# A change to a kernel

A Trainium2 kernel in raw Bass. Each change is traced through the code before it is run; then its result is given, and at the end why.

## The inputs

From the reference program:

~~~python
kernel_name = 'mk_flamingo_gated_d1_seqx_r8_e16fd3'
~~~

The reference program's inputs, by name, type and shape:

~~~text
x: float32 [32, 64, 128]
ctx_1024: float32 [32, 64, 128]
g_xattn: float32 [1]
g_ffn: float32 [1]
L0_xattn_w_q: float32 [128, 128]
L0_xattn_w_k: float32 [128, 128]
L0_xattn_w_v: float32 [128, 128]
L0_xattn_w_o: float32 [128, 128]
L0_ffn_Wr: float32 [128, 8]
L0_ffn_Wg: float32 [8, 128, 64]
L0_ffn_Wu: float32 [8, 128, 64]
L0_ffn_Wd: float32 [8, 64, 128]
L0_ffn_Sg: float32 [128, 128]
L0_ffn_Su: float32 [128, 128]
L0_ffn_Sd: float32 [128, 128]
L0_ffn_expert_bias: float32 [8]
~~~

## The kernel

This version passes the check below. Parts that the changes do not touch are left out, as marked.

~~~python
from contextlib import ExitStack
import concourse.bass as bass
from concourse import mybir
F32 = mybir.dt.float32
F32R = mybir.dt.float32r
U32 = mybir.dt.uint32
ALU = mybir.AluOpType
ACT = mybir.ActivationFunctionType
AX = mybir.AxisListType
P = 128
SEQ = 64
SEQS = P // SEQ
HEADS, HD = 16, 8
PAIRS = HEADS // 2
QUADS = 4
SCALE = HD ** -0.5
EPS = 1e-5
EXPERTS, FE, FS = 8, 64, 128
F0 = 6 * FE
# ... lines 20 to 33 stand in the diff
    last = n_tiles - 1
    with ExitStack() as stack:
        def sbuf(name, shape, dt=F32):
            return stack.enter_context(nc.sbuf_tensor(name, shape, dt))
        def sem(name):
            return stack.enter_context(nc.semaphore(name))
        cst = sbuf("cst", [P, C_END])
        wa = sbuf("wa", [P, A_END])
        we = sbuf("we", [P, E_END])
        we_hi = sbuf("we_hi", [P, E_D], F32R)
        we_lo = sbuf("we_lo", [P, E_D], F32R)
        bias = sbuf("bias", [P, EXPERTS])
        g_in = sbuf("g_in", [P, 2])
        g_tanh = sbuf("g_tanh", [P, 2])
# ... lines 48 to 63 stand in the diff
        vx = sbuf("vx", [P, 2, SEQS * QUADS, 2, 48])
        row_max = sbuf("row_max", [P, HEADS])
        probs = sbuf("probs", [P, 2, HEADS, SEQ])
        pT = sbuf("pT", [P, PAIRS, P])
        rden = sbuf("rden", [P, P])
# ... lines 69 to 77 stand in the diff
        top = sbuf("top", [P, 8])
        top_at = sbuf("top_at", [P, 8], U32)
        top_atf = sbuf("top_atf", [P, 8])
        e21 = sbuf("e21", [P, 1])
        den2 = sbuf("den2", [P, 1])
        half_p = sbuf("half_p", [P, 2])
        pick = sbuf("pick", [P, 2, EXPERTS])
        rw = sbuf("rw", [P, EXPERTS + FS // FE])
        th = sbuf("th", [P, FALL])
# ... lines 87 to 89 left out
        hT = sbuf("hT", [P, CHUNKS, P])
        def bank(name):
            return stack.enter_context(nc.psum_tensor(name, [P, 512], F32))
        ps_s = stack.enter_context(nc.psum_tensor("ps_s", [P, HEADS, SEQ], F32))
        ps_t = [bank("ps_t0"), bank("ps_t1")]
# ... lines 95 to 112 stand in the diff
        shifted = [sem("shifted0"), sem("shifted1")]
        probs_ready = [sem("probs_ready0"), sem("probs_ready1")]
        pT_ready = [sem("pT_ready0"), sem("pT_ready1")]
        pT_copied = [sem("pT_copied0"), sem("pT_copied1")]
# ... lines 117 to 123 stand in the diff
        sg_done = [sem("sg_done0"), sem("sg_done1")]
        hu_ready = [sem("hu_ready0"), sem("hu_ready1")]
        hw_ready = [sem("hw_ready0"), sem("hw_ready1")]
        logits_done, top_done, top_ready, e21_ready = sem("logits_done"), sem("top_done"), sem("top_ready"), sem("e21_ready")
        den2_done, p1_done, p2_done = sem("den2_done"), sem("p1_done"), sem("p2_done")
        picked, rw_done = sem("picked"), sem("rw_done")
        hT_ready = [sem("hT_ready0"), sem("hT_ready1")]
        hT_copied = [sem("hT_copied0"), sem("hT_copied1")]
        y2_ready, out_ready = sem("y2_ready"), sem("out_ready")
# ... lines 133 to 143 left out
        def exists(t):
            return 0 <= t <= last
        def tile_of(array, t):
            return array[:, bass.ds(t, 1), :].rearrange("p o d -> p (o d)")
        part = [slice(0, F0), slice(F0, FALL)]
        g_cols = [slice(E_G0, E_G0 + F0), slice(E_G1, E_G1 + F1)]
        u_cols = [slice(E_U0, E_U0 + F0 + EXPERTS), slice(E_U1, E_U1 + F1)]
        width = [F0, F1]
        chunks = [range(F0 // P), range(F0 // P, CHUNKS)]
        s_banks = [ps_s[:, 8 * c:8 * c + 8, :].rearrange("p h k -> p (h k)") for c in range(2)]
        def scores_bank(c, k):
            if k == 1:
                return (ps_g, ps_u)[c][:].rearrange("p (h k) -> p h k", k=SEQ)
            return ps_s[:, 8 * c:8 * c + 8, :]
        def gu_banks(f, k):
            return s_banks if f == 1 and k == last else (ps_g, ps_u)
        def probs_bank(c, k):
            return s_banks[c] if k == last else ps_t[c][:]
        def den_bank(k):
            return s_banks[0][:, 0:P] if k == last else D
        def v_window(slot, b, pair):
# ... lines 165 to 170 stand in the diff
            if f == 0 or k >= last - 1:
                eng.wait_ge(rw_done, t + 1)
            if k == last:
                eng.wait_ge(hT_ready[f], t)
            eng.wait_ge(hu_ready[f], t + 1)
            e0, e1 = part[f].start // FE, part[f].stop // FE
            eng.tensor_tensor(hw[:, part[f]].rearrange("p (e f) -> p e f", f=FE),
                              hu[:, part[f]].rearrange("p (e f) -> p e f", f=FE),
                              rw[:, e0:e1].rearrange("p (e o) -> p e o", o=1).broadcast_to([P, e1 - e0, FE]),
                              ALU.mult).then_inc(hw_ready[f], 1)
        @block.sync
# ... lines 182 to 187 stand in the diff
                sp.dma_start(ctx[:, k % 2, :], ctxT[:, bass.ds(t * P, P)]).then_inc(ctx_in[k % 2], 16)
            def store(t, k):
# ... lines 190 to 200 stand in the diff
            def step(s, k):
                if exists(k + 2):
                    load_context(s + 2, k + 2)
                if exists(k - 4):
                    store(s - 4, k - 4)
            def ending():
                for t in range(last - 3, last + 1):
                    store(t, t)
            run_steps(sp, beginning, step, ending)
            sp.wait_ge(stored, 16 * n_tiles)
        @block.scalar
# ... lines 212 to 228 stand in the diff
                copy_probs(0, 0, 0)
                copy_probs(0, 0, 1)
# ... lines 231 to 240 stand in the diff
                if 1 <= k < 3:
                    act.wait_ge(km_ready, t)
                act.copy(kT[:], K).then_inc(kT_ready, 1)
            def copy_values(t, k):
                if k >= 2:
                    act.wait_ge(pv_ready, t - 1)
                for h2 in range(2):
                    rows = slice(SEQ * h2, SEQ * (h2 + 1))
                    v_copy = act.copy(vx[rows, k % 2, :, :, HD * h2:HD * (h2 + 1)],
# ... lines 250 to 258 stand in the diff
            def copy_second_norm(t, k):
# ... lines 260 to 267 stand in the diff
                act.wait_ge(top_done, t + 1)
                act.activation(e21[:], top[:, 0:1], ACT.Exp, bias=top[:, 1:2], scale=-1.0).then_inc(e21_ready, 1)
            def copy_products(t, k, f):
                act.wait_ge(hT_ready[f], t + 1)
                act.copy(hT[:, chunks[f][0]:chunks[f][-1] + 1, :],
                         ps_t[f][:, 0:len(chunks[f]) * P].rearrange("p (c t) -> p c t", t=P)).then_inc(hT_copied[f], 1)
            def step(s, k):
# ... lines 275 to 282 left out
                if exists(k + 1):
                    copy_queries_and_keys(s + 1, k + 1)
                if exists(k - 1):
                    copy_probs(s - 1, k - 1, 1)
                if exists(k - 2):
                    tanh(s - 2, k - 2, 0)
# ... lines 289 to 296 stand in the diff
                if exists(k - 2):
                    tanh(s - 2, k - 2, 1)
                if k == last:
                    copy_probs(k, k, 0)
# ... lines 301 to 316 left out
            run_steps(act, beginning, step, ending)
        @block.gpsimd
        def _(pool):
            def beginning():
# ... lines 321 to 346 stand in the diff
                mask = head_mask.rearrange("p (o j u) -> p o j u", o=1, u=1).broadcast_to([P, SEQS, 4, SEQ])
                pool.tensor_tensor(km[:, k % 2, :, :, :], keys, mask, ALU.mult).then_inc(km_ready, 1)
            def router_weights(t, k):
# ... lines 350 to 356 stand in the diff
                    pool.wait_ge(pows_ready, 1)
                pool.wait_ge(top_ready, t + 1)
                pool.tensor_copy(top_atf[:], top_at[:])
                pool.wait_ge(p1_done, t + 1)
                pool.tensor_tensor(half_p[:, 1:2], e21[:], half_p[:, 0:1], ALU.mult).then_inc(p2_done, 1)
                if in_register(t):
                    pool.wait_ge(pows_ready, 1)
                pool.wait_ge(p2_done, t + 1)
                for i in range(2):
                    pick_i = pool.tensor_scalar(pick[:, i, :], iota, top_atf[:, i:i + 1], half_p[:, i:i + 1],
                                                ALU.is_equal, ALU.mult)
                pick_i.then_inc(picked, 1)
# ... lines 369 to 382 stand in the diff
                    router_weights(s - 2, k - 2)
# ... lines 384 to 392 stand in the diff
                weigh(pool, last, last, 1)
            run_steps(pool, beginning, step, ending)
        @block.vector
        def _(dve):
# ... lines 397 to 441 stand in the diff
                heads = slice(8 * c, 8 * c + 8)
                dve.tensor_reduce(row_max[:, heads], scores_bank(c, k), AX.X, ALU.max).then_inc(max_done[c], 1)
            def shift(t, k, c):
                dve.wait_ge(max_done[c], t + 1)
                heads = slice(8 * c, 8 * c + 8)
                dve.tensor_tensor(probs[:, k % 2, heads, :], scores_bank(c, k),
                                  row_max[:, heads].rearrange("p (h o) -> p h o", o=1).broadcast_to([P, 8, SEQ]),
                                  ALU.subtract).then_inc(shifted[c], 1)
# ... lines 450 to 452 left out
            def attention_output(t, k):
                dve.wait_ge(pv_ready, t + 1)
                dve.wait_ge(rden_done, t + 1)
                dve.tensor_tensor(oT[:], O, rden[:], ALU.mult).then_inc(oT_ready, 1)
            def first_residual(t, k):
# ... lines 458 to 487 stand in the diff
                dve.max(top[:], logits[:]).then_inc(top_done, 1)
            def router_index(t, k):
                if k == last:
                    dve.wait_ge(rw_done, t)
                if in_register(t):
                    dve.wait_ge(gates_ready, 1)
                dve.wait_ge(top_done, t + 1)
                dve.max_index(top_at[:], top[:], logits[:]).then_inc(top_ready, 1)
            def gated(t, k, f):
                dve.wait_ge(th_ready[f], t + 1)
                dve.scalar_tensor_tensor(sg[:, part[f]], th[:, part[f]], 1.0, gu_banks(f, k)[0][:, 0:width[f]],
                                         ALU.add, ALU.mult).then_inc(sg_done[f], 1)
            def gated_up(t, k, f):
                if f == 1:
                    dve.wait_ge(u_ready[f], t + 1)
                if k == last:
                    dve.wait_ge(hw_ready[f], t)
                dve.wait_ge(sg_done[f], t + 1)
                dve.tensor_tensor(hu[:, part[f]], sg[:, part[f]], gu_banks(f, k)[1][:, 0:width[f]], ALU.mult) \
# ... lines 507 to 515 stand in the diff
                    first_residual(s - 2, k - 2)
                    second_stats(s - 2, k - 2)
                if exists(k - 3):
                    gated(s - 3, k - 3, 1)
                if exists(k - 2):
# ... lines 521 to 530 stand in the diff
                    maximum(s, k, 0)
                if exists(k - 2):
                    second_norm_rest(s - 2, k - 2)
                if exists(k):
                    maximum(s, k, 1)
                    shift(s, k, 0)
                if exists(k - 2):
                    router_top(s - 2, k - 2)
                if exists(k):
# ... lines 540 to 547 stand in the diff
                if exists(k - 2):
                    gated(s - 2, k - 2, 0)
# ... lines 550 to 577 stand in the diff
                for f in range(2):
                    gated(last, last, f)
                    gated_up(last, last, f)
                weigh(dve, last, last, 0)
                second_residual(t, t)
                second_residual(last, last)
            run_steps(dve, beginning, step, ending)
        @block.tensor
        def _(pe):
# ... lines 587 to 608 stand in the diff
                                       ctx[:, k % 2, SEQ * b:SEQ * (b + 1)], wa[:, A_V + SEQ * h2:A_V + SEQ * (h2 + 1)],
                                       start=True, stop=True, tile_position=(0, SEQ * h2))
                mm.then_inc(qkv_ready, 1)
            def scores(t, k, half):
# ... lines 613 to 619 stand in the diff
                    pe.wait_ge(s_half_done, t + 1)
                for b in range(SEQS):
                    for quad in (half, half + 2):
                        rows = slice(32 * quad, 32 * quad + 32)
                        cols = slice(SEQ * b, SEQ * (b + 1))
                        heads = slice(4 * (quad % 2), 4 * (quad % 2) + 4)
                        mm = pe.matmul(scores_bank(quad // 2, k)[cols, heads, :], qT[rows, k % 2, cols],
# ... lines 627 to 634 stand in the diff
                for i in range(4):
                    h = 8 * c + 2 * i
                    mm = pe.transpose(probs_bank(c, k)[:, P * i:P * (i + 1)],
                                      probs[:, k % 2, h:h + 2, :].rearrange("p h k -> p (h k)"), ident)
                mm.then_inc(pT_ready[c], 1)
            def denominators(t, k):
                pe.wait_ge(pT_copied[0], t + 1)
                pe.wait_ge(pT_copied[1], t + 1)
                for c in range(2):
                    for quad in range(QUADS):
                        mm = pe.matmul(den_bank(k)[32 * quad:32 * quad + 32, :], cst[:, C_ONES + 32 * c:C_ONES + 32 * (c + 1)],
                                       pT[:, 2 * quad + c, :], start=(c == 0), stop=(c == 1), tile_position=(0, 32 * quad))
                mm.then_inc(den_ready, 1)
            def weighted_values(t, k):
                if k < 4:
                    pe.wait_ge(vx_ready, t + 1)
                if k == last:
                    pe.wait_ge(x2l_ready, t)
                for b in range(SEQS):
                    cols = slice(SEQ * b, SEQ * (b + 1))
                    for c in range(2):
                        for quad in range(QUADS):
                            pair = 2 * quad + c
                            mm = pe.matmul(O[32 * quad:32 * quad + 32, cols], v_window(k % 2, b, pair), pT[:, pair, cols],
# ... lines 659 to 669 stand in the diff
                pe.matmul(out_cols, x2h[:], we_hi[:, cols], start=False, stop=False)
                pe.matmul(out_cols, x2l[:], we_hi[:, cols], start=False, stop=True).then_inc(ready, 1)
            def gate(t, k, f):
                if f == 1 and k < last:
                    pe.wait_ge(sg_done[0], t + 1)
                three_passes(gu_banks(f, k)[0], g_cols[f], g_ready[f])
# ... lines 676 to 682 stand in the diff
                elif k < last:
# ... lines 684 to 691 stand in the diff
                mm.then_inc(hT_ready[f], 1)
            def down(t, k, f):
                if f == 0:
                    if exists(k + 4):
                        pe.wait_ge(vx_ready, t + 5)
                    elif exists(k - 1):
                        pe.wait_ge(out_ready, t)
                pe.wait_ge(hT_copied[f], t + 1)
                for c in chunks[f]:
                    mm = pe.matmul(Y2, hT[:, c, :], we[:, E_D + P * c:E_D + P * (c + 1)],
                                   start=(c == 0), stop=(c == CHUNKS - 1))
                if f == 1:
                    mm.then_inc(y2_ready, 1)
# ... lines 705 to 732 stand in the diff
                if exists(k - 1):
                    probs_transposed(s - 1, k - 1, 0)
                if exists(k - 2):
                    second_norm_transposed(s - 2, k - 2)
# ... lines 737 to 741 left out
                    probs_transposed(s - 1, k - 1, 1)
                if exists(k - 2):
                    up(s - 2, k - 2, 0)
                    gate(s - 2, k - 2, 0)
# ... lines 746 to 753 stand in the diff
                    down(s - 3, k - 3, 0)
                if exists(k - 1):
                    output_projection(s - 1, k - 1)
                if exists(k - 2):
# ... lines 758 to 767 left out
            def ending():
                t = last - 1
                second_norm_transposed(t, t)
# ... lines 771 to 773 left out
                weighted_values(last, last)
                up(t, t, 0)
                gate(t, t, 0)
                down(t - 1, t - 1, 1)
                output_projection(last, last)
                keep_warm(4, ps_t[1])
                gate(t, t, 1)
                up(t, t, 1)
                keep_warm(3, ps_t[1])
                second_norm_transposed(last, last)
                keep_warm(2, ps_t[1])
                up(last, last, 0)
                gate(last, last, 0)
                gate(last, last, 1)
                up(last, last, 1)
                for f in range(2):
                    products_transposed(t, t, f)
                for f in range(2):
                    down(t, t, f)
                keep_warm(2, ps_t[0])
                for f in range(2):
                    products_transposed(last, last, f)
                keep_warm(1, ps_g)
# ... lines 797 to 799 left out
def kernel(x, ctx_1024, g_xattn, g_ffn, L0_xattn_w_q, L0_xattn_w_k, L0_xattn_w_v, L0_xattn_w_o, L0_ffn_Wr,
           L0_ffn_Wg, L0_ffn_Wu, L0_ffn_Wd, L0_ffn_Sg, L0_ffn_Su, L0_ffn_Sd, L0_ffn_expert_bias):
    import numpy as np
    import concourse.bacc as bacc
    from concourse.bass_utils import run_bass_kernel_spmd
    shape = x.shape
    rows = shape[0] * shape[1]
# ... lines 807 to 812 stand in the diff
        for d in range(HD):
            consts[r, C_ONES + 32 * c + 16 * c + HD * (r // SEQ) + d] = 1
    wv = np.asarray(L0_xattn_w_v).reshape(PAIRS, 2, HD, P).transpose(1, 0, 2, 3).reshape(P, P)
    w_attn = np.concatenate([np.asarray(L0_xattn_w_q).T, np.asarray(L0_xattn_w_k).T, wv.T, np.asarray(L0_xattn_w_o).T], axis=1)
    def features(w, shared):
        return np.concatenate([np.asarray(w).transpose(1, 0, 2).reshape(P, EXPERTS * FE), np.asarray(shared)], axis=1)
    wg, wu = features(L0_ffn_Wg, L0_ffn_Sg), features(L0_ffn_Wu, L0_ffn_Su)
    wd = np.concatenate([np.asarray(L0_ffn_Wd).reshape(EXPERTS * FE, P), np.asarray(L0_ffn_Sd)], axis=0)
    wd = wd.reshape(CHUNKS, P, P).transpose(1, 0, 2).reshape(P, CHUNKS * P)
# ... lines 822 to 827 stand in the diff
        "w_attn": w_attn,
        "w_ffn": w_ffn,
        "expert_bias": np.asarray(L0_ffn_expert_bias),
    }
    arrays = {k: np.ascontiguousarray(v) for k, v in arrays.items()}
    nc = bacc.Bacc("TRN2", target_bir_lowering=False, num_devices=1)
    args = [nc.dram_tensor(k, v.shape, mybir.dt.from_np(v.dtype), kind="ExternalInput").ap() for k, v in arrays.items()]
    out = nc.dram_tensor("out", (rows, P), F32, kind="ExternalOutput").ap()
    block_kernel(nc, *args, out)
    got = run_bass_kernel_spmd(nc, [arrays], core_ids=[0])
    return got.results[0]["out"].reshape(shape)
~~~

## The check

Each version is built for the chip and then run in the instruction-level simulator with its race detector on. The run must end, and the outputs must be finite and agree with the reference within bounds. A version can fail by a data race, a semaphore race, a deadlock, NaN or inf, wrong values, a read of memory that it has not written, or a refusal by the build. The simulator fills memory that was never written with NaN and refuses most reads of bytes that still belong to an earlier tile.

## Change 1, to the kernel above

~~~diff
--- before.py
+++ after.py
@@ -20,14 +20,14 @@
 F1 = 2 * FE + FS
 FALL = F0 + F1
 CHUNKS = FALL // P
-C_ID, C_MASK, C_IOTA, C_ONES, C_END = 0, 128, 132, 140, 204
+C_CENTRE, C_HALF, C_MASK, C_ID, C_IOTA, C_ONES, C_END = 0, 128, 256, 260, 388, 396, 460
 A_Q, A_K, A_V, A_O, A_END = 0, 128, 256, 384, 512
 E_G0, E_U0, E_R = 0, F0, 2 * F0
 E_G1 = E_R + EXPERTS
 E_U1 = E_G1 + F1
 E_D = E_U1 + F1
 E_END = E_D + CHUNKS * P
-def block_kernel(nc, x, ctxT, gates, consts, w_attn, w_ffn, expert_bias, out):
+def block_kernel(nc, x, xT, ctxT, gates, consts, w_attn, w_ffn, expert_bias, out):
     n_tiles = x.shape[0] // P
     x_tiles = x.rearrange("(t p) d -> p t d", p=P)
     out_tiles = out.rearrange("(t p) d -> t p d", p=P)
@@ -48,16 +48,18 @@
         zeros = sbuf("zeros", [P, P])
         pows = sbuf("pows", [P, 3])
         ident = cst[:, C_ID:C_ID + P]
+        centre = cst[:, C_CENTRE:C_CENTRE + P]
+        half_centre = cst[:, C_HALF:C_HALF + P]
         head_mask = cst[:, C_MASK:C_MASK + 4]
         iota = cst[:, C_IOTA:C_IOTA + EXPERTS]
         x_all = sbuf("x_all", [P, n_tiles, P])
+        xT_all = sbuf("xT_all", [P, n_tiles, P])
+        wq = sbuf("wq", [P, P])
         ctx = sbuf("ctx", [P, 2, P])
         st1 = sbuf("st1", [P, 6])
         mv1 = sbuf("mv1", [P, 2])
         ve1 = sbuf("ve1", [P, 1])
-        rstd1 = sbuf("rstd1", [P, 1])
-        xln = sbuf("xln", [P, 2, P])
-        xlnT = sbuf("xlnT", [P, P])
+        rstd1 = sbuf("rstd1", [P, n_tiles])
         qT = sbuf("qT", [P, 2, P])
         kT = sbuf("kT", [P, P])
         km = sbuf("km", [P, 2, SEQS, 4, SEQ])
@@ -69,9 +71,9 @@
         oT = sbuf("oT", [P, P])
         st2 = sbuf("st2", [P, 6])
         mv2 = sbuf("mv2", [P, 2])
-        ve2 = sbuf("ve2", [P, 1])
-        rstd2 = sbuf("rstd2", [P, 1])
-        x2ln = sbuf("x2ln", [P, P])
+        ve2 = sbuf("ve2", [P, 2])
+        rstd2 = sbuf("rstd2", [P, 2])
+        x1 = sbuf("x1", [P, 2, P])
         x2h = sbuf("x2h", [P, P], F32R)
         x2l = sbuf("x2l", [P, P], F32R)
         logits = sbuf("logits", [P, EXPERTS])
@@ -95,18 +97,19 @@
         ps_g, ps_u, ps_qkv, ps_o = bank("ps_g"), bank("ps_u"), bank("ps_qkv"), bank("ps_o")
         Q, K, V, Y2 = (ps_qkv[:, P * i:P * (i + 1)] for i in range(4))
         O, X2T, Y1 = (ps_o[:, P * i:P * (i + 1)] for i in range(3))
-        XT = ps_t[0][:, 3 * P:4 * P]
+        WQ = ps_o[:, 3 * P:4 * P]
         D = ps_t[1][:, 0:P]
         consts_in, attn_in, ffn_in, small_in = sem("consts_in"), sem("attn_in"), sem("ffn_in"), sem("small_in")
         x_in = [sem("x_in0"), sem("x_in1"), sem("x_in2")]
+        xT_in = [sem("xT_in0"), sem("xT_in1"), sem("xT_in2")]
         ctx_in = [sem("ctx_in0"), sem("ctx_in1")]
         stored = sem("stored")
         zeros_set = sem("zeros_set")
+        wq_centred, wq_ready, we_centred = sem("wq_centred"), sem("wq_ready"), sem("we_centred")
         we_hi_ready, we_lo_ready = sem("we_hi_ready"), sem("we_lo_ready")
-        pows_ready, vx_zeroed, rw_half, gates_ready = sem("pows_ready"), sem("vx_zeroed"), sem("rw_half"), sem("gates_ready")
+        pows_ready, vx_zeroed, gates_ready = sem("pows_ready"), sem("vx_zeroed"), sem("gates_ready")
         st1_done, mv1_ready, ve1_done, rstd1_ready = sem("st1_done"), sem("mv1_ready"), sem("ve1_done"), sem("rstd1_ready")
-        xln_ready = sem("xln_ready")
-        xT_ready, xlnT_ready, qkv_ready = sem("xT_ready"), sem("xlnT_ready"), sem("qkv_ready")
+        qkv_ready = sem("qkv_ready")
         kT_ready, vx_ready, km_ready = sem("kT_ready"), sem("vx_ready"), sem("km_ready")
         s_half_done, scores_ready = sem("s_half_done"), sem("scores_ready")
         max_done = [sem("max_done0"), sem("max_done1")]
@@ -117,7 +120,7 @@
         den_ready, rden_done, pv_ready = sem("den_ready"), sem("rden_done"), sem("pv_ready")
         oT_ready, y1_ready, x1_done = sem("oT_ready"), sem("y1_ready"), sem("x1_done")
         st2_done, mv2_ready, ve2_done, rstd2_ready = sem("st2_done"), sem("mv2_ready"), sem("ve2_done"), sem("rstd2_ready")
-        x2ln_ready, x2T_ready, x2h_ready, x2l_ready = sem("x2ln_ready"), sem("x2T_ready"), sem("x2h_ready"), sem("x2l_ready")
+        x2T_ready, x2h_ready, x2l_ready = sem("x2T_ready"), sem("x2h_ready"), sem("x2l_ready")
         g_ready = [sem("g_ready0"), sem("g_ready1")]
         u_ready = [sem("u_ready0"), sem("u_ready1")]
         th_ready = [sem("th_ready0"), sem("th_ready1")]
@@ -165,6 +168,10 @@
             c = pair % 2
             return vx[:, slot, QUADS * b + pair // 2, :, :].rearrange("p c w -> p (c w)")[:, 32 * c:32 * c + 32]
         loads = [slice(0, 2), slice(2, 4), slice(4, n_tiles)]
+        pieces = [(ps_o[:, P:P + F1], slice(E_G1, E_G1 + F1), half_centre),
+                  (ps_t[0][:, 0:F1], slice(E_U1, E_U1 + F1), centre),
+                  (ps_g[:, 0:F0], slice(E_G0, E_G0 + F0), half_centre),
+                  (ps_u[:, 0:F0 + EXPERTS], slice(E_U0, E_U0 + F0 + EXPERTS), centre)]
         def in_register(t):
             return not isinstance(t, int)
         def weigh(eng, t, k, f):
@@ -182,6 +189,9 @@
         def _(sp):
             def load_x(i):
                 sp.dma_start(x_all[:, loads[i], :], x_tiles[:, loads[i], :]).then_inc(x_in[i], 16)
+            def load_xT(i):
+                sp.dma_start(xT_all[:, loads[i], :],
+                             xT[:, loads[i].start * P:loads[i].stop * P].rearrange("p (t d) -> p t d", d=P)).then_inc(xT_in[i], 16)
             def load_context(t, k):
                 if k >= 2:
                     sp.wait_ge(qkv_ready, t - 1)
@@ -190,11 +200,14 @@
                 sp.wait_ge(out_ready, t + 1)
                 sp.dma_start(out_tiles[bass.ds(t, 1), :, :].rearrange("o p d -> p (o d)"), tile_of(x_all, t)).then_inc(stored, 16)
             def beginning():
-                load_x(0)
                 sp.dma_start(wa[:], w_attn).then_inc(attn_in, 16)
                 load_context(0, 0)
+                load_xT(0)
                 load_context(1, 1)
+                load_x(0)
+                load_xT(1)
                 load_x(1)
+                load_xT(2)
                 load_x(2)
                 load_context(2, 2)
                 load_context(3, 3)
@@ -212,17 +225,18 @@
         def _(act):
             def beginning():
                 act.dma_start(cst[:], consts).then_inc(consts_in, 16)
+                act.dma_start(we[:], w_ffn).then_inc(ffn_in, 16)
                 act.dma_start(g_in[:], gates.partition_broadcast(P)).then_inc(small_in, 16)
                 act.dma_start(bias[:], expert_bias.partition_broadcast(P)).then_inc(small_in, 16)
-                act.dma_start(we[:], w_ffn).then_inc(ffn_in, 16)
+                act.wait_ge(wq_centred, 1)
+                act.activation(wq[:], WQ, ACT.Copy, scale=SCALE).then_inc(wq_ready, 1)
+                for t in range(2):
+                    copy_queries_and_keys(t, t)
+                    if t == 0:
+                        act.wait_ge(vx_zeroed, 1)
+                    copy_values(t, t)
                 act.wait_ge(small_in, 32)
                 act.activation(g_tanh[:], g_in[:], ACT.Tanh).then_inc(gates_ready, 1)
-                act.wait_ge(vx_zeroed, 1)
-                for t in range(2):
-                    copy_norm(t, t)
-                    copy_queries_and_keys(t, t)
-                    copy_values(t, t)
-                copy_norm(2, 2)
                 exponentials(0, 0, 0)
                 exponentials(0, 0, 1)
                 copy_queries_and_keys(2, 2)
@@ -231,10 +245,9 @@
                 exponentials(1, 1, 0)
                 exponentials(1, 1, 1)
                 copy_values(2, 2)
-                copy_norm(3, 3)
-            def copy_norm(t, k):
-                act.wait_ge(xT_ready, t + 1)
-                act.copy(xlnT[:], XT).then_inc(xlnT_ready, 1)
+                for i, (centred, cols, _) in enumerate(pieces):
+                    act.wait_ge(we_centred, i + 1)
+                    act.copy(we_hi[:, cols], centred).then_inc(we_hi_ready, 1)
             def copy_queries_and_keys(t, k):
                 act.wait_ge(qkv_ready, t + 1)
                 act.copy(qT[:, k % 2, :], Q)
@@ -250,9 +263,13 @@
                                       V[rows, :].rearrange("p (bg c d) -> p bg c d", c=2, d=HD))
                 v_copy.then_inc(vx_ready, 1)
             def exponentials(t, k, c):
+                if in_register(t):
+                    act.wait_ge(gates_ready, 1)
+                if c == 0:
+                    act.wait_ge(rstd1_ready, t + 1)
                 act.wait_ge(shifted[c], t + 1)
                 half = probs[:, k % 2, 8 * c:8 * c + 8, :]
-                act.activation(half, half, ACT.Exp, scale=SCALE).then_inc(probs_ready[c], 1)
+                act.activation(half, half, ACT.Exp, scale=rstd1[:, bass.ds(t, 1)]).then_inc(probs_ready[c], 1)
             def copy_probs(t, k, c):
                 act.wait_ge(pT_ready[c], t + 1)
                 act.copy(pT[:, 4 * c:4 * c + 4, :], probs_bank(c, k).rearrange("p (c t) -> p c t", t=P)).then_inc(pT_copied[c], 1)
@@ -260,8 +277,11 @@
                 act.wait_ge(x2T_ready, t + 1)
                 act.copy(x2h[:], X2T).then_inc(x2h_ready, 1)
             def tanh(t, k, f):
+                if f == 0:
+                    act.wait_ge(rstd2_ready, t + 1)
                 act.wait_ge(g_ready[f], t + 1)
-                act.activation(th[:, part[f]], gu_banks(f, k)[0][:, 0:width[f]], ACT.Tanh, scale=0.5).then_inc(th_ready[f], 1)
+                act.activation(th[:, part[f]], gu_banks(f, k)[0][:, 0:width[f]], ACT.Tanh, scale=rstd2[:, k % 2:k % 2 + 1]) \
+                   .then_inc(th_ready[f], 1)
             def top_ratio(t, k):
                 if k == last:
                     act.wait_ge(rw_done, t)
@@ -289,8 +309,6 @@
                     top_ratio(s - 2, k - 2)
                 if exists(k + 1):
                     copy_values(s + 1, k + 1)
-                if exists(k + 2):
-                    copy_norm(s + 2, k + 2)
                 if exists(k):
                     exponentials(s, k, 0)
                     exponentials(s, k, 1)
@@ -321,26 +339,29 @@
                 pool.memset(pows[:, 0:1], -0.5)
                 pool.memset(pows[:, 2:3], EPS)
                 pool.memset(pows[:, 1:2], -1.0).then_inc(pows_ready, 1)
-                pool.memset(rw[:], 0.5).then_inc(rw_half, 1)
                 pool.wait_ge(pows_ready, 1)
-                pool.wait_ge(rw_half, 1)
-                first_inverse_root(0)
-                first_inverse_root(1)
                 pool.wait_ge(consts_in, 16)
                 masked_keys(0, 0)
+                first_inverse_root(0, 0)
                 masked_keys(1, 1)
-                first_inverse_root(2)
-                first_inverse_root(3)
+                first_inverse_root(1, 1)
+                first_inverse_root(2, 2)
+                first_inverse_root(3, 3)
                 masked_keys(2, 2)
-            def first_inverse_root(t):
-                inverse_root(t, mv1, ve1, rstd1, mv1_ready, ve1_done, rstd1_ready)
-            def second_inverse_root(t):
-                inverse_root(t, mv2, ve2, rstd2, mv2_ready, ve2_done, rstd2_ready)
+            def first_inverse_root(t, k):
+                if k > 0:
+                    pool.wait_ge(rstd1_ready, t)
+                inverse_root(t, mv1, ve1[:], rstd1[:, bass.ds(t, 1)], mv1_ready, ve1_done, rstd1_ready)
+            def second_inverse_root(t, k):
+                slot = slice(k % 2, k % 2 + 1)
+                inverse_root(t, mv2, ve2[:, slot], rstd2[:, slot], mv2_ready, ve2_done, rstd2_ready)
             def inverse_root(t, mv, ve, rstd, mv_ready, ve_done, rstd_ready):
                 pool.wait_ge(mv_ready, t + 1)
-                pool.tensor_tensor(ve[:], mv[:, 1:2], pows[:, 2:3], ALU.add).then_inc(ve_done, 1)
+                pool.tensor_tensor(ve, mv[:, 1:2], pows[:, 2:3], ALU.add).then_inc(ve_done, 1)
+                if in_register(t):
+                    pool.wait_ge(pows_ready, 1)
                 pool.wait_ge(ve_done, t + 1)
-                pool.tensor_tensor(rstd[:], ve[:], pows[:, 0:1], ALU.pow).then_inc(rstd_ready, 1)
+                pool.tensor_tensor(rstd, ve, pows[:, 0:1], ALU.pow).then_inc(rstd_ready, 1)
             def masked_keys(t, k):
                 pool.wait_ge(kT_ready, t + 1)
                 keys = kT[:].rearrange("p (b o k) -> p b o k", b=SEQS, o=1).broadcast_to([P, SEQS, 4, SEQ])
@@ -350,7 +371,7 @@
                 if in_register(t):
                     pool.wait_ge(pows_ready, 1)
                 pool.wait_ge(e21_ready, t + 1)
-                pool.tensor_scalar(den2[:], e21[:], 2.0, 2.0, ALU.mult, ALU.add).then_inc(den2_done, 1)
+                pool.tensor_scalar(den2[:], e21[:], 1.0, ve2[:, k % 2:k % 2 + 1], ALU.add, ALU.mult).then_inc(den2_done, 1)
                 pool.wait_ge(den2_done, t + 1)
                 pool.tensor_tensor(half_p[:, 0:1], den2[:], pows[:, 1:2], ALU.pow).then_inc(p1_done, 1)
                 if in_register(t):
@@ -369,14 +390,16 @@
                 if k == last:
                     pool.wait_ge(hw_ready[1], t)
                 pool.wait_ge(picked, t + 1)
+                both = rstd2[:, k % 2:k % 2 + 1].broadcast_to([P, FS // FE])
+                pool.tensor_tensor(rw[:, EXPERTS:EXPERTS + FS // FE], both, both, ALU.mult)
                 pool.tensor_tensor(rw[:, 0:EXPERTS], pick[:, 0, :], pick[:, 1, :], ALU.add).then_inc(rw_done, 1)
             def step(s, k):
                 if exists(k - 2):
-                    second_inverse_root(s - 2)
+                    second_inverse_root(s - 2, k - 2)
                 if exists(k - 3):
                     weigh(pool, s - 3, k - 3, 1)
                 if exists(k + 2):
-                    first_inverse_root(s + 2)
+                    first_inverse_root(s + 2, k + 2)
                 if exists(k + 1):
                     masked_keys(s + 1, k + 1)
                 if exists(k - 2):
@@ -384,9 +407,9 @@
                     weigh(pool, s - 2, k - 2, 0)
             def ending():
                 t = last - 1
-                second_inverse_root(t)
+                second_inverse_root(t, t)
                 weigh(pool, t - 1, t - 1, 1)
-                second_inverse_root(last)
+                second_inverse_root(last, last)
                 router_weights(t, t)
                 weigh(pool, t, t, 0)
                 router_weights(last, last)
@@ -397,45 +420,41 @@
             def beginning():
                 dve.memset(zeros[:], 0.0).then_inc(zeros_set, 1)
                 dve.memset(vx[:], 0.0).then_inc(vx_zeroed, 1)
-                for t in range(2):
-                    first_stats(t, t)
-                    first_mean(t, t)
-                    first_norm(t, t)
-                split_weights()
-                first_stats(2, 2)
-                first_mean(2, 2)
+                first_stats(0, 0)
+                first_mean(0, 0)
                 maximum(0, 0, 0)
-                first_norm(2, 2)
                 maximum(0, 0, 1)
                 shift(0, 0, 0)
                 shift(0, 0, 1)
-                first_stats(3, 3)
-                first_mean(3, 3)
+                first_stats(1, 1)
+                first_mean(1, 1)
                 maximum(1, 1, 0)
                 maximum(1, 1, 1)
-                first_norm(3, 3)
                 shift(1, 1, 0)
                 shift(1, 1, 1)
+                for t in range(2, 4):
+                    first_stats(t, t)
+                    first_mean(t, t)
                 inverse_denominators(0, 0)
                 attention_output(0, 0)
-            def split_weights():
-                dve.wait_ge(ffn_in, 16)
-                dve.tensor_copy(we_hi[:], we[:, 0:E_D]).then_inc(we_hi_ready, 1)
-                dve.wait_ge(we_hi_ready, 1)
-                dve.tensor_tensor(we_lo[:], we[:, 0:E_D], we_hi[:].bitcast(F32), ALU.subtract).then_inc(we_lo_ready, 1)
+                for i, (centred, cols, _) in enumerate(pieces):
+                    dve.wait_ge(we_hi_ready, i + 1)
+                    dve.tensor_tensor(we_lo[:, cols], centred, we_hi[:, cols].bitcast(F32), ALU.subtract).then_inc(we_lo_ready, 1)
             def first_stats(t, k):
                 for i, tiles in enumerate(loads):
                     if k == tiles.start:
                         dve.wait_ge(x_in[i], 16)
+                if 0 < k < 4:
+                    dve.wait_ge(mv1_ready, k)
                 dve.bn_stats(st1[:], tile_of(x_all, t)).then_inc(st1_done, 1)
             def first_mean(t, k):
                 if not exists(k - 4):
                     dve.wait_ge(st1_done, k + 1)
+                if in_register(t):
+                    dve.wait_ge(gates_ready, 1)
+                if k > 0:
+                    dve.wait_ge(ve1_done, t)
                 dve.bn_aggr(mv1[:], st1[:]).then_inc(mv1_ready, 1)
-            def first_norm(t, k):
-                dve.wait_ge(rstd1_ready, t + 1)
-                dve.tensor_scalar(xln[:, k % 2, :], tile_of(x_all, t), mv1[:, 0:1], rstd1[:, 0:1], ALU.subtract, ALU.mult) \
-                   .then_inc(xln_ready, 1)
             def maximum(t, k, c):
                 if c == 0:
                     dve.wait_ge(scores_ready, t + 1)
@@ -458,30 +477,28 @@
                 if k == 0:
                     dve.wait_ge(gates_ready, 1)
                 dve.wait_ge(y1_ready, t + 1)
-                dve.scalar_tensor_tensor(tile_of(x_all, t), Y1, g_tanh[:, 0:1], tile_of(x_all, t),
+                dve.scalar_tensor_tensor(x1[:, k % 2, :], Y1, g_tanh[:, 0:1], tile_of(x_all, t),
                                          ALU.mult, ALU.add).then_inc(x1_done, 1)
             def second_stats(t, k):
                 if in_register(t):
                     dve.wait_ge(gates_ready, 1)
                 dve.wait_ge(x1_done, t + 1)
-                dve.bn_stats(st2[:], tile_of(x_all, t)).then_inc(st2_done, 1)
+                dve.bn_stats(st2[:], x1[:, k % 2, :]).then_inc(st2_done, 1)
             def second_mean(t, k):
                 if in_register(t):
                     dve.wait_ge(gates_ready, 1)
                 dve.wait_ge(st2_done, t + 1)
                 dve.bn_aggr(mv2[:], st2[:]).then_inc(mv2_ready, 1)
-            def second_norm(t, k):
-                dve.wait_ge(rstd2_ready, t + 1)
-                dve.tensor_scalar(x2ln[:], tile_of(x_all, t), mv2[:, 0:1], rstd2[:, 0:1], ALU.subtract, ALU.mult) \
-                   .then_inc(x2ln_ready, 1)
             def second_norm_rest(t, k):
                 dve.wait_ge(x2h_ready, t + 1)
                 dve.tensor_tensor(x2l[:], X2T, x2h[:].bitcast(F32), ALU.subtract).then_inc(x2l_ready, 1)
             def router_top(t, k):
                 if k == 0:
                     dve.wait_ge(small_in, 32)
+                dve.wait_ge(rstd2_ready, t + 1)
                 dve.wait_ge(u_ready[0], t + 1)
-                dve.tensor_tensor(logits[:], ps_u[:, F0:F0 + EXPERTS], bias[:], ALU.add).then_inc(logits_done, 1)
+                dve.scalar_tensor_tensor(logits[:], ps_u[:, F0:F0 + EXPERTS], rstd2[:, k % 2:k % 2 + 1], bias[:],
+                                         ALU.mult, ALU.add).then_inc(logits_done, 1)
                 if in_register(t):
                     dve.wait_ge(gates_ready, 1)
                 dve.wait_ge(logits_done, t + 1)
@@ -507,9 +524,11 @@
                    .then_inc(hu_ready[f], 1)
             def second_residual(t, k):
                 dve.wait_ge(y2_ready, t + 1)
-                dve.scalar_tensor_tensor(tile_of(x_all, t), Y2, g_tanh[:, 1:2], tile_of(x_all, t),
+                dve.scalar_tensor_tensor(tile_of(x_all, t), Y2, g_tanh[:, 1:2], x1[:, k % 2, :],
                                          ALU.mult, ALU.add).then_inc(out_ready, 1)
             def step(s, k):
+                if exists(k - 4):
+                    second_residual(s - 4, k - 4)
                 if exists(k + 2):
                     first_stats(s + 2, k + 2)
                 if exists(k - 2):
@@ -521,10 +540,6 @@
                     second_mean(s - 2, k - 2)
                 if exists(k - 3):
                     gated_up(s - 3, k - 3, 1)
-                if exists(k - 2):
-                    second_norm(s - 2, k - 2)
-                if exists(k - 4):
-                    second_residual(s - 4, k - 4)
                 if exists(k + 2):
                     first_mean(s + 2, k + 2)
                 if exists(k):
@@ -540,8 +555,6 @@
                     shift(s, k, 1)
                 if exists(k - 2):
                     router_index(s - 2, k - 2)
-                if exists(k + 2):
-                    first_norm(s + 2, k + 2)
                 if exists(k - 1):
                     inverse_denominators(s - 1, k - 1)
                     attention_output(s - 1, k - 1)
@@ -550,28 +563,26 @@
                     gated_up(s - 2, k - 2, 0)
             def ending():
                 t = last - 1
+                second_residual(t - 2, t - 2)
                 first_residual(t, t)
                 second_stats(t, t)
                 gated(t - 1, t - 1, 1)
                 second_mean(t, t)
                 gated_up(t - 1, t - 1, 1)
-                second_norm(t, t)
-                second_residual(t - 2, t - 2)
                 second_norm_rest(t, t)
                 inverse_denominators(last, last)
                 attention_output(last, last)
                 router_top(t, t)
                 router_index(t, t)
+                second_residual(t - 1, t - 1)
                 first_residual(last, last)
                 second_stats(last, last)
+                second_mean(last, last)
                 gated(t, t, 0)
-                second_mean(last, last)
+                second_norm_rest(last, last)
                 gated_up(t, t, 0)
                 gated(t, t, 1)
-                second_norm(last, last)
                 gated_up(t, t, 1)
-                second_residual(t - 1, t - 1)
-                second_norm_rest(last, last)
                 router_top(last, last)
                 router_index(last, last)
                 weigh(dve, t, t, 1)
@@ -587,22 +598,28 @@
             def keep_warm(count, bank):
                 for _ in range(count):
                     pe.matmul(bank[:, 0:P], zeros[:], zeros[:], start=True, stop=True)
-            def norm_transposed(t, k):
-                if k == 0:
-                    pe.wait_ge(consts_in, 16)
-                pe.wait_ge(xln_ready, t + 1)
-                pe.transpose(XT, xln[:, k % 2, :], ident).then_inc(xT_ready, 1)
+            def centred_queries():
+                pe.wait_ge(consts_in, 16)
+                pe.wait_ge(attn_in, 16)
+                pe.matmul(WQ, centre, wa[:, A_Q:A_Q + P], start=True, stop=True).then_inc(wq_centred, 1)
+            def centred_weights():
+                pe.wait_ge(ffn_in, 16)
+                pe.wait_ge(shifted[1], 2)
+                for centred, cols, matrix in pieces:
+                    pe.matmul(centred, matrix, we[:, cols], start=True, stop=True).then_inc(we_centred, 1)
             def projections(t, k):
-                if k == 0:
-                    pe.wait_ge(attn_in, 16)
                 pe.wait_ge(ctx_in[k % 2], (t - (k % 2)) * 8 + 16)
                 if exists(k - 5):
                     pe.wait_ge(out_ready, t - 4)
-                elif k >= 1:
+                if k >= 1:
                     pe.wait_ge(vx_ready, t)
-                pe.wait_ge(xlnT_ready, t + 1)
+                for i, tiles in enumerate(loads):
+                    if k == tiles.start:
+                        pe.wait_ge(xT_in[i], 16)
                 pe.matmul(K, wa[:, A_K:A_K + P], ctx[:, k % 2, :], start=True, stop=True)
-                pe.matmul(Q, wa[:, A_Q:A_Q + P], xlnT[:], start=True, stop=True)
+                if k == 0:
+                    pe.wait_ge(wq_ready, 1)
+                pe.matmul(Q, wq[:], tile_of(xT_all, t), start=True, stop=True)
                 for b in range(SEQS):
                     for h2 in range(2):
                         mm = pe.matmul(V[SEQ * h2:SEQ * (h2 + 1), SEQ * b:SEQ * (b + 1)],
@@ -613,7 +630,7 @@
                 if half == 0:
                     if k == 2:
                         pe.wait_ge(shifted[1], 1)
-                    elif k == last:
+                    elif k > 2:
                         pe.wait_ge(shifted[1], t)
                     pe.wait_ge(km_ready, t + 1)
                 else:
@@ -627,8 +644,8 @@
                                        km[rows, k % 2, b, :, :], start=True, stop=True, tile_position=(32 * quad, SEQ * b))
                 mm.then_inc(scores_ready if half else s_half_done, 1)
             def probs_transposed(t, k, c):
-                if c == 0 and not exists(k - 2):
-                    pe.wait_ge(xlnT_ready, min(t + 3, n_tiles))
+                if c == 0 and k == 1:
+                    pe.wait_ge(we_lo_ready, 2)
                 if exists(k - 2) and k < last:
                     pe.wait_ge(hT_copied[c], t - 1)
                 pe.wait_ge(probs_ready[c], t + 1)
@@ -659,11 +676,13 @@
                                            start=(c == 0), stop=(c == 1), tile_position=(0, 32 * quad))
                 mm.then_inc(pv_ready, 1)
             def output_projection(t, k):
+                if k == 0:
+                    pe.wait_ge(we_lo_ready, 1)
                 pe.wait_ge(oT_ready, t + 1)
                 pe.matmul(Y1, oT[:], wa[:, A_O:A_O + P], start=True, stop=True).then_inc(y1_ready, 1)
             def second_norm_transposed(t, k):
-                pe.wait_ge(x2ln_ready, t + 1)
-                pe.transpose(X2T, x2ln[:], ident).then_inc(x2T_ready, 1)
+                pe.wait_ge(x1_done, t + 1)
+                pe.transpose(X2T, x1[:, k % 2, :], ident).then_inc(x2T_ready, 1)
             def three_passes(ps, cols, ready):
                 out_cols = ps[:, 0:cols.stop - cols.start]
                 pe.matmul(out_cols, x2h[:], we_lo[:, cols], start=True, stop=False)
@@ -676,7 +695,7 @@
             def up(t, k, f):
                 if f == 0:
                     if k == 0:
-                        pe.wait_ge(we_lo_ready, 1)
+                        pe.wait_ge(we_lo_ready, len(pieces))
                     if k == last:
                         pe.wait_ge(hu_ready[1], t)
                     pe.wait_ge(x2l_ready, t + 1)
@@ -684,8 +703,8 @@
                     pe.wait_ge(hu_ready[0], t + 1)
                 three_passes(gu_banks(f, k)[1], u_cols[f], u_ready[f])
             def products_transposed(t, k, f):
-                if f == 0 and k + 4 <= last:
-                    pe.wait_ge(xlnT_ready, t + 5)
+                if f == 0 and exists(k + 1):
+                    pe.wait_ge(pT_copied[0], t + 2)
                 pe.wait_ge(hw_ready[f], t + 1)
                 for i, c in enumerate(chunks[f]):
                     mm = pe.transpose(ps_t[f][:, P * i:P * (i + 1)], hw[:, P * c:P * (c + 1)], ident)
@@ -705,28 +724,25 @@
             def beginning():
                 pe.wait_ge(zeros_set, 1)
                 keep_warm(9, ps_u)
-                norm_transposed(0, 0)
+                centred_queries()
                 keep_warm(1, ps_u)
                 projections(0, 0)
-                norm_transposed(1, 1)
-                keep_warm(5, ps_g)
+                keep_warm(4, ps_g)
                 projections(1, 1)
                 scores(0, 0, 0)
                 scores(0, 0, 1)
                 scores(1, 1, 0)
                 scores(1, 1, 1)
-                norm_transposed(2, 2)
-                keep_warm(1, ps_t[1])
                 projections(2, 2)
+                keep_warm(4, ps_o)
                 probs_transposed(0, 0, 0)
                 probs_transposed(0, 0, 1)
-                keep_warm(4, ps_o)
+                keep_warm(2, ps_o)
                 denominators(0, 0)
                 weighted_values(0, 0)
-                norm_transposed(3, 3)
+                centred_weights()
                 scores(2, 2, 0)
                 output_projection(0, 0)
-                keep_warm(2, ps_t[1])
             def step(s, k):
                 if exists(k):
                     scores(s, k, 1)
@@ -746,8 +762,6 @@
                 if exists(k - 1):
                     denominators(s - 1, k - 1)
                     weighted_values(s - 1, k - 1)
-                if exists(k + 2):
-                    norm_transposed(s + 2, k + 2)
                 if exists(k + 1):
                     scores(s + 1, k + 1, 0)
                 if exists(k - 3):
@@ -807,6 +821,8 @@
     consts = np.zeros((P, C_END), np.float32)
     r = np.arange(P)
     consts[r, C_ID + r] = 1
+    consts[:, C_CENTRE:C_CENTRE + P] = np.eye(P) - 1 / P
+    consts[:, C_HALF:C_HALF + P] = (np.eye(P) - 1 / P) / 2
     consts[r, C_MASK + r % 32 // HD] = 1
     consts[:, C_IOTA:C_IOTA + EXPERTS] = np.arange(EXPERTS)
     for c in range(2):
@@ -822,6 +838,7 @@
     w_ffn = np.concatenate([wg[:, :F0], wu[:, :F0], np.asarray(L0_ffn_Wr), wg[:, F0:], wu[:, F0:], wd], axis=1)
     arrays = {
         "x": np.asarray(x).reshape(rows, P),
+        "xT": np.asarray(x).reshape(rows, P).T,
         "ctxT": np.asarray(ctx_1024).reshape(rows, P).T,
         "gates": np.concatenate([np.asarray(g_xattn), np.asarray(g_ffn)]),
         "consts": consts,
~~~

### Trace

1. Hunks in order.
- Constants: `C_CENTRE`, `C_HALF` are added, `C_END` is 460; `xT` is a new argument.
- SBUF: `xT_all`, `wq` and `x1` (two slots) are added, `rstd1` is [P, n_tiles], `ve2`/`rstd2` have two columns; `xln`, `xlnT`, `x2ln` go.
- PSUM names: `XT` goes, `WQ = ps_o[:, 384:512]` comes. Semaphores `xT_in`, `wq_centred`, `wq_ready`, `we_centred` come; `xln_ready`, `xT_ready`, `xlnT_ready`, `x2ln_ready`, `rw_half` go.
- `pieces` lists four products, in ps_o, ps_t[0], ps_g and ps_u.
- Sync: loads of xT, new order.
- Scalar: `WQ` copied with SCALE, `copy_norm` gone, `rstd1` and `rstd2` as activation scales, pieces copied to `we_hi`.
- Pool: new order of roots, `ve2` in the router denominator, `rw` shared columns = rstd2 squared.
- Vector: norms gone, `we_lo` by pieces, `x1` replaces the in-place residual, `second_residual` moved to the head of the step.
- PE: `centred_queries`, `centred_weights`, new waits in projections, scores, probs_transposed, output_projection, up and products_transposed.
- Host: centring matrices and `xT`.

2. Do the column ranges cover `we_hi`? F0 = 384 and F1 = 256. E_R = 768, E_G1 = 776, E_U1 = 1032, E_D = 1288. Pieces: 0:384, 384:776, 776:1032, 1032:1288. The whole [P, E_D] is written. Each product has at most 392 fp32 columns, inside one bank. `up(0,0,0)` waits `we_lo_ready` for 4, which follows all four `we_hi_ready` increments.

3. Does the algebra hold? `wq` = centre times Wq, scaled by SCALE, so `wq.T @ xT` is the centred query without 1/std. The exponential applies `rstd1`, one value per query partition, after the maximum is subtracted; a positive factor keeps the maximum. The gate is g/2, `tanh(rstd*g/2)` is right, and (1+tanh)*(g/2)*u lacks rstd squared. `den2 = (e21 + 1) * ve2`, whose inverse is p0 times rstd squared. The shared columns get `both * both`. The router columns use `centre`, and logits are multiplied by `rstd2`. The values agree.

4. Can the beginning deadlock? PE computes `WQ` after both DMAs; Scalar copies it, and `projections(0,0)` waits `wq_ready`. Scalar copies Q, K, V of tile 0 (vx_ready 1), then PE projects tile 1. Pool masks keys 0, takes root 0 (mv1_ready 1, given before `maximum(0,0,0)`), and masks keys 1. Vector issues `first_mean(1,1)` after waiting `ve1_done` 1. Root 1 gives rstd1_ready 2 for `exponentials(1,1,0)`. Means 2 and 3 wait ve1_done 2 and 3, both from Pool, which gives them before `masked_keys(2,2)`. `centred_weights` waits `shifted[1]` 2, reached by `shift(1,1,1)`. Scalar then reaches the pieces after `copy_values(2,2)`, which waits pv_ready 1. No cycle shows.

5. Is `x1` safe with two slots? At step k, `second_residual(k-4)` reads slot k%2 before `first_residual(k-2)` writes it, on one queue. In the ending, tile last-2 is finished before `first_residual(last)`. PE's transpose read of the earlier occupant precedes X2T's copies and so its `y2_ready`. The wait `y2_ready` for tile k-4 needs products whose `gated_up` was issued in Vector's step k-1; part of the PE step that issues `down` with f=1 is left out, but the ending shows it before the output projection of the following tile.

6. Are `rstd2` and `ve2` ready for their readers? `router_top` and `tanh` f=0 wait `rstd2_ready`. Pool's router waits `e21_ready`, which follows `top_done` and so `rstd2_ready`, itself behind `ve2_done`. That chain also covers the read of `both`.

7. Piece by piece, are the PSUM banks free when `centred_weights` writes? PE order is `denominators(0,0)`, `weighted_values(0,0)`, `centred_weights()`.
- ps_g and ps_u held scores of tile 1. `pe.wait_ge(shifted[1], 2)` comes after both shifts on Vector's queue. Free.
- ps_t[0] held the transposed probabilities; `denominators` waited `pT_copied[0]` 1. Free. The next user, `probs_transposed(1,1,0)`, waits `we_lo_ready` 2.
- ps_o is the first. Piece 0 writes `ps_o[:, P:P + F1]`, columns 128:384, all 128 partitions.

8. Who else uses ps_o then? `weighted_values(0,0)` writes O, columns 0:128, and gives `pv_ready` 1. Vector runs `attention_output(0,0)`: `dve.wait_ge(pv_ready, t + 1)`, `dve.wait_ge(rden_done, t + 1)`, then `dve.tensor_tensor(oT[:], O, rden[:], ALU.mult).then_inc(oT_ready, 1)`. It reads ps_o on every quadrant. Its bytes differ from piece 0's, so does the bank matter? The Trainium skill (PSUM) states that a TensorE write and a VectorE read in the same bank and quadrant at once collide even at disjoint columns, and tells the author to guard by bank, not address.

9. Does some wait order them? PE waits after `weighted_values` are only `ffn_in` 16 and `shifted[1]` 2. Vector's queue has `shift(1,1,1)`, then stats and means of tiles 2 and 3, `inverse_denominators(0,0)`, `attention_output(0,0)`. So `shifted[1]` 2 is given before the read of O, and does not cover it. The first wait on `oT_ready` is in `output_projection(0,0)`, after all four pieces. In the other direction, Vector's first wait on `we_hi_ready` comes after `attention_output`, so nothing holds the read behind piece 0 either. `pv_ready`, one of the counts that Vector's read waits for, is given as PE moves on to piece 0: unless w_ffn arrives late, the two can run side by side.

10. Does the surrounding code keep banks apart where bytes are disjoint? `weighted_values(last,last)` waits `x2l_ready` although O and X2T are different columns of ps_o; `down` waits `vx_ready` t+5 although Y2 and V are different columns of ps_qkv; the removed `xlnT_ready` wait in `products_transposed` did it for `XT` at columns 384:512. These waits serve bank exclusion, and piece 0 lacks its own.

11. Scalar's read of piece 0: `act.wait_ge(we_centred, 1)`, then the copy from ps_o. It too is unordered with Vector's read of O, a read-read pair in one bank, which the same page also counts as a collision. Y1 over piece 0 is closed by `we_lo_ready` 1. WQ against later ps_o writes is closed by `wq_ready`.

12. Remaining waits: `scores` for k > 2 waits `shifted[1]` t, so ps_s is read out. `products_transposed` waits `pT_copied[0]` t+2 before reusing ps_t[0]. `projections` waits `vx_ready` t for every k ≥ 1. These close.

13. The forecast: values and wait counts hold, but piece 0 of the centred weights is written into ps_o with no ordering against Vector's read of O for tile 0. That is a PSUM bank conflict early in the run, met before any output. The remaining doubt is whether timing, such as a late w_ffn load, separates them for the detector.

Verdict before the run: it fails with a data race (chance of passing: 14 in 100).

### Result

The version failed with a data race.

~~~text
PsumBankConflict: PSUM bank conflict (core 0): DVE READ(ps_o) and the earlier PE WRITE(ps_o) both use PSUM bank 7, partitions 0-31, and nothing orders them: the earlier instruction is PE instruction #88 and engine DVE is only synchronized with PE instructions through #87.
Prior Instruction I-1228 :  PE Matmult wait:S[shifted1]>=2 out=[dt.float32@ps_o_set+128:[[512, 128], [1, 256]]] in=[dt.float32@we_set+776:[[1928, 128], [1, 256]], dt.float32@cst_set+128:[[460, 128], [1, 128]]] start_tensor_calc=True stop_tensor_calc=True tile_size=(128, 128) tile_position=(0, 0)  update:S[we_centred]++1
Current Instruction I-731 : DVE TensorTensor wait:S[rden_done]>=1 out=[dt.float32@oT_set:[[128, 128], [1, 128]]] in=[dt.float32@ps_o_set:[[512, 128], [1, 128]], dt.float32@rden_set:[[128, 128], [1, 128]]] op=AluOpType.mult  update:S[oT_ready]++1
~~~

## Trying a fix

Steps 8 and 9 found it: Matmult I-1228 is piece 0 at `ps_o_set+128`, TensorTensor I-731 is `attention_output(0, 0)` reading O, both in bank 7. `centred_weights` needs `oT_ready` 1 before piece 0; that also puts step 11's Scalar read behind Vector's.

~~~diff
--- before.py
+++ after.py
@@ -606,4 +606,5 @@
                 pe.wait_ge(ffn_in, 16)
                 pe.wait_ge(shifted[1], 2)
+                pe.wait_ge(oT_ready, 1)
                 for centred, cols, matrix in pieces:
                     pe.matmul(centred, matrix, we[:, cols], start=True, stop=True).then_inc(we_centred, 1)
~~~

`oT_ready` reaches 1 when Vector has read O, so piece 0 and Scalar's copy follow that read. Vector reaches it through means 2 and 3 and `rden_done`, none of which needs a piece, so no cycle arises; `output_projection(0, 0)` waits for the same count later. No wait count changes. The doubt is a second fault in the steps or the ending, where some lines are left out. Chance of passing: 80 in 100.

The patched version failed with a data race.

~~~text
RaceCondition: Single-core race (core 0)
WRITE(x1) without proper synchronization with prior op READ(x1) which is DVE instruction #61, but this WRITE is only synchronized with DVE instructions through #59.
Prior Instruction I-832 : DVE TensorScalarPtr out=[dt.float32@x_all_set:R[DVE_tmp_830][[2048, 128], [1, 128]]] in=[dt.float32@ps_qkv_set+384:[[512, 128], [1, 128]], dt.float32@g_tanh_set+1:[[2, 128], [1, 1]], dt.float32@x1_set:[[256, 128], [1, 128]]] op0=AluOpType.mult reverse0=False op1=AluOpType.add reverse1=False apply_transpose=False is_tensor_scalar_addr=False is_scalar_tensor_tensor=True is_tensor_tensor_scan=False negate_second_output=False  update:S[out_ready]++1
[cut]
~~~

### A second try, on top of the first

The bank conflict is gone; another fault now shows. I-832, DVE #61, is `second_residual` reading an `x1` slot; a DVE write of that slot, hence `first_residual` two tiles later, knows DVE only through #59. Queue order does not suffice, and its `y1_ready` wait does not cover #61. `second_residual` of tile t-2 brings `out_ready` to t-1, so that wait closes it. The log is cut after I-832. A cycle is also hidden in the ending: Vector's `second_norm_rest(last, last)` needs PE's `second_norm_transposed(last, last)`, queued behind `up(t, t, 1)`, which waits `hu_ready[0]` from `gated_up(t, t, 0)`, now queued behind `second_norm_rest`. It returns to just before `router_top(last, last)`, its place in the passing kernel.

~~~diff
--- before.py
+++ after.py
@@ -478,4 +478,6 @@
                     dve.wait_ge(gates_ready, 1)
                 dve.wait_ge(y1_ready, t + 1)
+                if exists(k - 2):
+                    dve.wait_ge(out_ready, t - 1)
                 dve.scalar_tensor_tensor(x1[:, k % 2, :], Y1, g_tanh[:, 0:1], tile_of(x_all, t),
                                          ALU.mult, ALU.add).then_inc(x1_done, 1)
@@ -580,8 +582,8 @@
                 second_mean(last, last)
                 gated(t, t, 0)
-                second_norm_rest(last, last)
                 gated_up(t, t, 0)
                 gated(t, t, 1)
                 gated_up(t, t, 1)
+                second_norm_rest(last, last)
                 router_top(last, last)
                 router_index(last, last)
~~~

Each `first_residual` now waits for the `out_ready` that its slot's earlier reader gave, in the steps and twice in the ending; that reader is always earlier in Vector's queue, so the wait cannot block. With `second_norm_rest(last, last)` after `gated_up(t, t, 1)`, `up(t, t, 1)` gets its count first. `x2l` is still written before `up(last, last, 0)` starts. A further race in left-out Scalar or PE lines is the main doubt. Chance of passing: 76 in 100.

The patched version passed the check.

The run confirms both waits and the reordered ending together on the simulator; the patched version was not run on a chip. It cures the refused pairs. The cycle was read from the code, and no run tested that hunk alone. "Each `first_residual` now waits" is false: `if exists(k - 2)` leaves out tiles 0 and 1, whose slots have no earlier reader. Nor is it so that the wait "cannot block": it holds Vector until the earlier reader has finished, but it cannot deadlock. All four pieces now wait for `oT_ready`, though only piece 0 is in `ps_o`. With piece 0 listed last, the wait moved directly in front of it and the counts renumbered, the other three would not wait for it (not run).

## Why change 1 failed

The rule is the one that the Trainium skill's PSUM page gives: keep engines apart by bank and quadrant, not by address. The starting kernel centred no weights on PE, so between the products in `O` and the wait on `oT_ready` in `output_projection(0, 0)` nothing wrote `ps_o`.

The second fault has its own rule, as the second message shows: for the race detector, a write by Vector that reuses a slot needs a wait or an explicit drain that covers the slot's last reader, even when both are on Vector's queue. The starting kernel kept the residual in `x_all`, where each tile has its own columns, so no slot was reused.

A run on a chip can be harmed when PE's write and Vector's read overlap: the PSUM page reports error 1004 and wrong read data for a matmul against a VectorE read. A late w_ffn load could hide it (not run).

The trace in hindsight. The forecast was right about the first message. Steps 8 and 9 decided it and hold.

Step 5 is false in two places. It closed the reuse of `x1` because both accesses are "on one queue"; the second run refused that pair. It also says that the ending issues `down` with f=1 before the output projection of the following tile; `down(t - 1, t - 1, 1)` is for tile last-2 and stands before `output_projection(last, last)`, two tiles later. The second slip does not touch the verdict. The first hid a fault that would have failed the version on its own account.

Step 4 asked about deadlock for the beginning alone. The ending, where the change moved `second_norm_rest(last, last)`, was not traced for a cycle; the tries found one there by reading, and no run showed it. Step 13's claim that the wait counts hold is therefore false for that ending: by the cycle, Vector's wait there on `x2h_ready` could not be met.

Step 11's Scalar read against Vector's read of `O` was not reported; the wait on `oT_ready` orders it as well. The doubt about w_ffn timing is settled for the checker: the pair was refused.

To carry over. When a change borrows free columns of a PSUM bank for a new matmul, list every other engine's access to that bank in the quadrants that the matmul writes, and find for each the wait that orders it before or after the matmul. A semaphore raised earlier on that engine's queue does not cover a later read. When it replaces per-tile storage by slots, find the wait for each slot's last reader too; for the race detector, sharing Vector's queue is not that wait.
